# A change to a kernel

A Trainium2 kernel in raw Bass. Each change is traced through the code before it is run; then its result is given, and at the end why.

## The inputs

From the reference program:

~~~python
kernel_name = 'mk_cond_seq_d2_seqx_r4_d69f15'
~~~

The reference program's inputs, by name, type and shape:

~~~text
x: float32 [16, 256, 256]
cond_1024: float32 [16, 256]
condB_cfgscale: float32 [16]
L0_cond_norm_in_w: float32 [256]
L0_cond_pre_w: float32 [256, 256]
L0_cond_harm_w: float32 [256, 16]
L0_cond_harm_b: float32 [256]
L0_cond_style_w: float32 [256, 256]
L0_cond_merge_w: float32 [256, 512]
L0_cond_merge_b: float32 [256]
L0_cond_ffn_w1: float32 [1024, 256]
L0_cond_ffn_b1: float32 [1024]
L0_cond_ffn_w2: float32 [256, 1024]
L0_cond_ffn_b2: float32 [256]
L0_cond_norm_out_w: float32 [256]
L1_cond_W_ada: float32 [256, 256]
L1_cond_b_ada: float32 [256]
L1_cond_ln1_g: float32 [256]
L1_cond_ln1_b: float32 [256]
L1_cond_Wqkv: float32 [3072, 256]
L1_cond_qn_g: float32 [64]
L1_cond_qn_b: float32 [64]
L1_cond_kn_g: float32 [64]
L1_cond_kn_b: float32 [64]
L1_cond_Wout: float32 [256, 1024]
L1_cond_mlp_g: float32 [256]
L1_cond_mlp_b: float32 [256]
L1_cond_Wgate: float32 [8, 256]
L1_cond_fc1s: float32 [8, 1024, 256]
L1_cond_b1s: float32 [8, 1024]
L1_cond_fc2s: float32 [8, 256, 1024]
L1_cond_b2s: float32 [8, 256]
~~~

## The kernel

This version passes the check below. Parts that the changes do not touch are left out, as marked.

~~~python
from contextlib import ExitStack
import numpy as np
import concourse.bass as bass
from concourse import mybir
F32 = mybir.dt.float32
F32R = mybir.dt.float32r
I32 = mybir.dt.int32
U32 = mybir.dt.uint32
ALU = mybir.AluOpType
ACT = mybir.ActivationFunctionType
AX = mybir.AxisListType.X
P = 128
NB, T, D = 16, 256, 256
TT, KT = T // P, D // P
# ... lines 15 to 18 left out
H, HD = 16, 64
HW = H * HD
# ... lines 21 to 26 left out
def live(b):
    return not isinstance(b, int) or 0 <= b < NB
def wait(eng, sem, per, b, n):
    if n <= 0:
        b, n = b - 1, n + per
    if live(b):
        eng.wait_ge(sem, b * per + n)
class Links:
    def __init__(self, eng, sem):
        self.eng, self.sem, self.base, self.n = eng, sem, 0, 0
    def __call__(self, ins):
        ins.then_inc(self.sem, 1)
        self.n += 1
        self.eng.wait_ge(self.sem, self.base + self.n)
    def settle(self):
        self.eng.wait_ge(self.sem, self.base + self.n)
# ... lines 43 to 46 left out
        self.before = self.base + self.n
# ... lines 48 to 52 left out
def rsqrt_op(nc, k, v, y, t):
# ... lines 54 to 56 left out
    if k == 1:
        return vec.tensor_scalar(y.bitcast(I32), t.bitcast(I32), -1.0, float(MAGIC), ALU.mult, ALU.add)
# ... lines 59 to 62 left out
    return vec.scalar_tensor_tensor(y, t, 1.5, y, ALU.add, ALU.mult)
def moments_op(nc, k, stats, mean, var, d):
    vec = nc.vector
    if k == 0:
        return vec.tensor_tensor(d, stats[:, :, 1], stats[:, :, 4], ALU.subtract)
    if k == 1:
        return vec.tensor_tensor(mean, stats[:, :, 1], stats[:, :, 4], ALU.add)
    if k == 2:
        return vec.tensor_tensor(var, stats[:, :, 2], stats[:, :, 5], ALU.add)
# ... lines 72 to 75 left out
    if k == 5:
        return vec.tensor_scalar(var, var, 1.0 / D, LN_EPS, ALU.mult, ALU.add)
    return vec.scalar_tensor_tensor(var, d, 0.25, var, ALU.mult, ALU.add)
# ... lines 79 to 96 left out
def build(nc, a, out):
    top = ExitStack()
    with top:
# ... lines 100 to 103 left out
        banks = [top.enter_context(nc.psum_tensor(f"bank{i}", [P, 512], F32)) for i in range(8)]
# ... lines 105 to 113 left out
        landing, center, wgate = sbuf(top, "landing", [P, 4, H // 2 * T]), sbuf(top, "center", [P, P]), sbuf(top, "wgate", [P, KT, E])
# ... lines 115 to 126 left out
        def load_attention(sp):
            for t, src in ((qk_raw, a["wqk"].rearrange("(m p) n -> p m n", p=P)), (center[:, :], a["center"]),
                           (v_raw, a["wv"].rearrange("(k p) n -> p k n", p=P)), (o_raw, a["wout"].rearrange("(k p) n -> p k n", p=P)),
                           (wgate[:, :, :], a["wgate"].rearrange("(k p) n -> p k n", p=P))):
                sp.dma_start(t, src).then_inc(att_loaded, 16)
# ... lines 132 to 140 left out
def first_block(nc, a, exponent, banks, ident, x1_rows, hbias, cols, target_rows, load_attention, weights, rows_of, sbuf, sems):
# ... lines 142 to 145 left out
    with s:
# ... lines 147 to 152 left out
        with ExitStack() as u:
# ... lines 154 to 169 left out
            def low_part(eng, i):
                hi, lo, at, n, _, _ = pieces[i]
                return eng.tensor_tensor(lo[:, :, :].rearrange("p k n -> p (k n)"), raw[:, at:at + n],
                                         hi[:, :, :].rearrange("p k n -> p (k n)").bitcast(F32), ALU.subtract)
            with nc.Block() as block:
                @block.sync
                def _(sp):
                    for t, src in ((ident[:, :], a["ident"]), (harm[:, :], a["harm"]), (harm_w[:, :], a["harm_w"]),
# ... lines 178 to 182 left out
                        sp.dma_start(t, src).then_inc(consts_in, 16)
# ... lines 184 to 188 left out
                def _(act):
                    for (_, _, at, n, src, k), arrived in zip(pieces, weights_in):
                        act.dma_start(raw[:, at:at + n].rearrange("p (k n) -> p k n", k=k),
                                      src.rearrange("(k p) n -> p k n", p=P)).then_inc(arrived, 16)
# ... lines 193 to 199 left out
                    for (hi, _, at, n, _, _), arrived in zip(pieces, weights_in):
                        act.wait_ge(arrived, 16)
                        nc.scalar.activation(hi[:, :, :].rearrange("p k n -> p (k n)"), raw[:, at:at + n], ACT.Copy).then_inc(hi_done, 1)
# ... lines 203 to 228 left out
                def _(dve):
# ... lines 230 to 240 left out
                    for m in range(KT):
                        link(nc.vector.tensor_scalar(hbias[:, m, :], banks[2][:, m * NB:(m + 1) * NB],
                                                     cols[:, LN1_B + m:LN1_B + m + 1], cols[:, B_ADA + m:B_ADA + m + 1],
                                                     ALU.add, ALU.add))
                    dve.wait_ge(harm_done, 1)
                    for t in range(TT):
                        last = nc.vector.tensor_tensor(gate[:, t, :], banks[1][:, t * D:(t + 1) * D], harm_b[:, :], ALU.add)
# ... lines 248 to 286 left out
        def at(t, step):
            return isinstance(t, int) and t == step
        def steps(eng, step, link=None, per=0):
            for t in range(FIRST, LOOP):
                step(t)
            with eng.Fori(0, LOOPS) as i:
# ... lines 293 to 299 left out
        with nc.Block() as block:
# ... lines 301 to 333 left out
            def _(pe):
                def transposes(bank, src):
                    for k in range(KT):
                        for t in range(TT):
                            last = nc.tensor.transpose(bank[:, k * T + t * P:k * T + (t + 1) * P], src[:, t, k * P:(k + 1) * P], ident[:, :])
# ... lines 339 to 388 left out
                def step(t):
                    old, now, nxt, far, new = t - 1, t, t + 1, t + 2, t + 3
# ... lines 391 to 401 left out
                    if live(old):
                        ffn2(old, 0)
                        ffn2(old, 1)
# ... lines 405 to 434 left out
            def _(act):
                def gelu(b, g):
# ... lines 437 to 444 left out
                    nc.scalar.activation(hid_h[:, 2 * g:2 * g + 2, :], hid[:, 2 * g:2 * g + 2, :], ACT.Copy).then_inc(hid_hi, 1)
                def squares(src, dead, to):
                    for i in range(TT):
                        last = nc.scalar.activation(dead[:, i, :], src[:, i, :], ACT.Square, accum_out=to[:, i:i + 1])
                    return last
                def weight_high(f):
                    act.wait_ge(centered, f + 1)
                    nc.scalar.activation(wq_h[:, f // 4, f % 4 * 512:(f % 4 + 1) * 512], wq_banks[f][:, :], ACT.Copy).then_inc(wq_hi, 1)
                def step(t):
# ... lines 454 to 461 left out
                    if live(new):
                        wait(act, xn_T, 1, new, 1)
                        wait(act, folded, 1, new - 1, 1)
                        for k in range(KT):
                            last = nc.scalar.activation(xnT[:, k, 0:T], xn_bank[:, k * T:(k + 1) * T], ACT.Copy,
# ... lines 467 to 472 left out
                    if live(far):
                        wait(act, xT_in, 16, far, 16)
                        wait(act, mrg_done, 1, nxt, 1)
                        nc.scalar.activation(xT_h[:, :, :], xT[:, :, :], ACT.Copy).then_inc(xT_hi, 1)
# ... lines 477 to 482 left out
                    if live(far):
                        wait(act, bl_T, 1, far, 1)
                        wait(act, mrg_done, 1, nxt, 1)
                        nc.scalar.activation(bl_h[:, :, :].rearrange("p k t -> p (k t)"), bl_bank[:, :], ACT.Copy).then_inc(bl_hi, 1)
                    if live(now):
                        gelu(now, 1)
                    if live(nxt):
                        wait(act, h_T, 1, nxt, 1)
                        wait(act, h_split, 1, now, 1)
                        for k in range(KT):
                            last = nc.scalar.activation(hT[:, k, :], hn_bank[:, k * T:(k + 1) * T], ACT.Copy,
# ... lines 494 to 507 left out
                    if at(t, NB - 3):
                        act.wait_ge(att_loaded, 80)
                        for k in range(KT):
                            nc.scalar.activation(wq_h[:, k, 2 * HW:], v_raw[:, k, :], ACT.Copy).then_inc(wv_hi, 1)
# ... lines 512 to 519 left out
            def _(pool):
                def hidden_low(b, g):
                    wait(pool, hid_hi, G1, b, g + 1)
                    nc.gpsimd.tensor_tensor(hid_l[:, 2 * g:2 * g + 2, :], hid[:, 2 * g:2 * g + 2, :],
                                            hid_h[:, 2 * g:2 * g + 2, :].bitcast(F32), ALU.subtract).then_inc(hid_lo, 1)
                nc.gpsimd.memset(exponent[:, :], -0.5).then_inc(exponent_set, 1)
                pool.wait_ge(exponent_set, 1)
                def step(t):
                    old, now, nxt, far, new, next_ = t - 1, t, t + 1, t + 2, t + 3, t + 4
                    if live(old):
                        hidden_low(old, G1 - 1)
# ... lines 531 to 541 left out
                    if live(old):
                        wait(pool, x_again_in, 16, old, 16)
                        wait(pool, x1_done, 1, old - 1, 1)
                        nc.gpsimd.tensor_tensor(x_b2[:, :, :], x_again[:, :, :], ffn_b2[:, :].unsqueeze(1).to_broadcast([P, TT, D]), ALU.add).then_inc(x_kept, 1)
                    if live(new):
                        wait(pool, padded, 1, new, 1)
                        nc.gpsimd.tensor_tensor(pair[:, :, :], xnT[:, :, 0:T + 2], xnT[:, :, 1:T + 3], ALU.add).then_inc(paired, 1)
                        wait(pool, paired, 1, new, 1)
                        wait(pool, fold_split, 1, new - 1, 1)
                        nc.gpsimd.tensor_tensor(fold[:, :, :], pair[:, :, 0:T], pair[:, :, 2:T + 2], ALU.add).then_inc(folded, 1)
# ... lines 552 to 555 left out
                    if live(far):
                        wait(pool, xT_hi, 1, far, 1)
                        nc.gpsimd.tensor_tensor(xT_l[:, :, :], xT[:, :, :], xT_h[:, :, :].bitcast(F32), ALU.subtract).then_inc(xT_lo, 1)
                    if at(t, NB):
                        pool.wait_ge(a_hi, 1)
                        nc.gpsimd.tensor_tensor(fold_l[:, :, :], fold[:, :, :], fold_h[:, :, :].bitcast(F32), ALU.subtract).then_inc(a_lo, 1)
# ... lines 562 to 566 left out
            def _(dve):
                link = Links(dve, links)
                def split(hi, lo, src):
                    link(nc.vector.tensor_copy(hi, src))
                    return nc.vector.tensor_tensor(lo, src, hi.bitcast(F32), ALU.subtract)
                def weight_low(f):
                    dve.wait_ge(wq_hi, f + 1)
                    hi = wq_h[:, f // 4, f % 4 * 512:(f % 4 + 1) * 512]
                    nc.vector.tensor_tensor(wq_l[:, f // 4, f % 4 * 512:(f % 4 + 1) * 512], wq_banks[f][:, :], hi.bitcast(F32), ALU.subtract).then_inc(wq_lo, 1)
                def step(t):
                    old, now, nxt, far, new, next_ = t - 1, t, t + 1, t + 2, t + 3, t + 4
                    if live(far):
# ... lines 579 to 584 left out
                        for i in range(TT):
                            last = nc.vector.tensor_tensor_reduce(out=junk[:, :], in0=gf[:, i, :], in1=trow_b[:, 0:D], scale=1.0,
                                                                  scalar=0.0, op0=ALU.mult, op1=ALU.add, accum_out=dots[:, i:i + 1])
# ... lines 588 to 592 left out
                    if at(t, NB - 1):
                        dve.wait_ge(spread_out, 1)
                        for n in range(TT):
                            nc.vector.tensor_scalar(x_t[:, n, :], x_t[:, n, :], moment[:, n, 0:1], rstd[:, n:n + 1], ALU.subtract, ALU.mult).then_inc(normed_x, 1)
# ... lines 597 to 602 left out
                    if live(nxt):
                        wait(dve, mrg_done, 1, nxt, 1)
                        wait(dve, hn_done, 1, nxt - 1, 1)
                        nc.vector.tensor_tensor(y[:, :, :], mrg_bank[:, :].rearrange("p (t d) -> p t d", t=TT),
                                                merge_b[:, :].unsqueeze(1).to_broadcast([P, TT, D]), ALU.add).then_inc(y_done, 1)
# ... lines 608 to 610 left out
                    if live(far):
# ... lines 612 to 614 left out
                        link(nc.vector.tensor_scalar(dots[:, :], dots[:, :], trow_b[:, D:D + 1], 1.0, ALU.mult, ALU.add))
                        link(nc.vector.tensor_scalar(mix[:, :], dots[:, :], trow_b[:, D + 1:D + 2], None, ALU.mult))
                        link(nc.vector.tensor_scalar(keep[:, :], mix[:, :], -1.0, 1.0, ALU.mult, ALU.add))
# ... lines 618 to 620 left out
                    if live(nxt):
                        wait(dve, y_squared, 1, nxt, 1)
                        nc.vector.tensor_scalar(y_sums[:, :], y_sums[:, :], 1.0 / D, RMS_EPS, ALU.mult, ALU.add).then_inc(y_ready, 1)
                    if live(far):
                        for i in range(TT):
                            last = nc.vector.scalar_tensor_tensor(blend[:, i, :], trow_b[:, 0:D], mix[:, i:i + 1], gfs[:, i, :], ALU.mult, ALU.add)
# ... lines 627 to 633 left out
                    if live(next_):
                        wait(dve, x_squared, 1, next_, 1)
                        nc.vector.tensor_scalar(x_sums[:, :], x_sums[:, :], 1.0 / D, RMS_EPS, ALU.mult, ALU.add).then_inc(x_ready, 1)
                    if live(far):
                        wait(dve, bl_hi, 1, far, 1)
                        wait(dve, mrg_done, 1, nxt, 1)
                        nc.vector.tensor_tensor(bl_l[:, :, :].rearrange("p k t -> p (k t)"), bl_bank[:, :],
                                                bl_h[:, :, :].rearrange("p k t -> p (k t)").bitcast(F32), ALU.subtract).then_inc(bl_lo, 1)
                    if live(old):
                        wait(dve, ffn2_done, TT, old, TT)
                        wait(dve, x_kept, 1, old, 1)
                        wait(dve, x1_out, 16, old - 1, 16)
                        nc.vector.tensor_tensor(x1[:, :, :], out_bank[:, :].rearrange("p (t d) -> p t d", t=TT), x_b2[:, :, :],
                                                ALU.add).then_inc(x1_done, 1)
# ... lines 648 to 657 left out
                    if at(t, NB - 2):
# ... lines 659 to 665 left out
                        nc.vector.tensor_scalar(var_eps[:, :], moment[:, :, 1], LN_EPS, None, ALU.add).then_inc(spread_in, 1)
                        for k in range(KT):
                            dve.wait_ge(wv_hi, k + 1)
                            nc.vector.tensor_tensor(wq_l[:, k, 2 * HW:], v_raw[:, k, :], wq_h[:, k, 2 * HW:].bitcast(F32), ALU.subtract)
                        weight_low(0)
                        weight_low(1)
                        nc.vector.tensor_scalar(cols[:, QN_G:QN_B + 1], cols[:, QN_G:QN_B + 1], -HD ** -0.5, None, ALU.mult).then_inc(q_scaled, 1)
# ... lines 673 to 681 left out
TR_FILLS = [("x2", 0, 1), ("gates", 0, 3), ("proj", 0, 4), ("qk", 0, 5), ("qk", 1, 6), ("qk", 2, 7), ("h", 0, 8), ("qk", 3, 9),
            ("proj", 1, 10), ("qk", 4, 11), ("qk", 5, 12), ("qk", 6, 13), ("qk", 7, 14)]
TR_LAG = {"h": 2, "proj": -1, "x2": -2, "gates": -2, "qk": 1}
TR_PER = {"h": 1, "proj": TT, "x2": 1, "gates": 1, "qk": 8}
PAIRS = H // 2
# ... lines 687 to 693 left out
OUT_STATS_PAIR, OUT_ROOT_PAIR, OUT_APPLY_PAIR = 7, 1, 2
X2_PAIR = 6
QKC = 4
def pair_at(t, s, lag, odd):
    return (t, s - lag, odd) if s >= lag else (t - 1, s - lag + PAIRS, 1 - odd)
def values_at(t, s, odd):
    if isinstance(t, int) and t == NB - 1:
        return [(t - 1, PAIRS - 1, 1 - odd)] if s == 0 else [(t, s - 2, odd)] if s > 1 else []
    return [pair_at(t, s, 1, odd)]
def taken_at(t, s, odd):
    if isinstance(t, int) and t == NB - 1:
        return [pair_at(t, s, 2, odd)] if s < 2 else [(t, s - 3, odd)] if s > 2 else []
    if isinstance(t, int) and t == NB:
        return [(t - 1, q, 1 - odd) for q in {0: (PAIRS - 3, PAIRS - 2), 2: (PAIRS - 1,)}.get(s, ())]
    return [pair_at(t, s, 2, odd)]
def chunks_at(t, s):
    if s < 0:
        t, s = t - 1, s + PAIRS
    return [(t + 2 if j < AHEAD else t + 1, j) for j in range(len(CHUNKS)) if CHUNK_PAIRS[j] == s]
def fill_at(t, i):
    if i < 0:
        t, i = t - 1, i + 2 * PAIRS
# ... lines 716 to 719 left out
def attention(nc, exponent, weights, rows_of, banks, ident, x1_rows, hbias, cols, x2_rows, logit, out, a, halves, sbuf, sems):
# ... lines 721 to 724 left out
    with s:
# ... lines 726 to 732 left out
        ssq = sbuf(s, "ssq", [P, TT, 2 * H])
        rq, rt = sbuf(s, "rq", [P, TT, 2 * H]), sbuf(s, "rt", [P, 2 * H])
# ... lines 735 to 740 left out
        o_h, o_l = ([sbuf(s, f"o_{p}{i}", [P, HW // P, T], F32R) for i in range(2)] for p in "hl")
        x2 = sbuf(s, "x2", [P, TT, D])
        proj = sbuf(s, "proj", [P, TT, D])
        x2T = proj
        ew_raw = sbuf(s, "ew_raw", [P, 512])
        ew_h, ew_l = (sbuf(s, f"ew_{p}", [P, 512], F32R) for p in "hl")
        tr, chunk_bank, score_bank, pT_bank, o_bank = banks[0], banks[1:3], banks[3:5], banks[5:7], banks[7]
        (x1_again_in, tr_proj, tr_x2, tr_gates, tr_qk, out_proj, out_x2, out_gates, out_qk,
         chunk_done, chunk_out, summed, rooted, normed, scored, lowest, exped, inverted, shared, pT_done, pT_act, pT_dve,
         pv_done, o_hi, o_lo, x2_done, x2_stored, ew_in, ew_hi, ew_lo, ew_stored, out_spread, out_root, out_normed, x2n_stored, wo_hi, wo_lo, links) = sems(
            s, "x1_again_in tr_proj tr_x2 tr_gates tr_qk out_proj out_x2 out_gates out_qk "
               "chunk_done chunk_out summed rooted normed scored lowest exped inverted shared pT_done pT_act pT_dve "
# ... lines 753 to 758 stand in the diff
            while True:
                at -= 1
                if at < 0:
                    at, t = at + len(TR_FILLS), t - 1
                    if isinstance(t, int) and t < -3:
                        return
                n, j, _ = TR_FILLS[at]
                b = t + TR_LAG[n]
                if live(b):
                    eng.wait_ge(drained[n], b * TR_PER[n] + j + 1)
                    return
        def steps(eng, step, link=None, per=0):
            for t in (-2, -1, 0, 1):
                step(t, t % 2)
            with eng.Fori(0, NB // 2 - 3) as i:
# ... lines 774 to 781 left out
        with nc.Block() as block:
            @block.sync
            def _(sp):
                def load_piece(b, c):
                    if c < 2:
                        src = a["fc1s"][bass.ds(b * P, P), c * 512:(c + 1) * 512]
                        dst = ew_raw[:, :]
                    else:
                        src = a["fc2s"][bass.ds(b * (4 * P) + (c - 2) * 2 * P, 2 * P), :].rearrange("(k p) n -> p k n", p=P)
                        dst = ew_raw[:, :].rearrange("p (k n) -> p k n", n=D)
                    sp.dma_start(dst, src).then_inc(ew_in, 16)
                def pieces(b, cs):
                    for c in cs:
                        if live(b):
                            wait(sp, ew_lo, 4, b, c + 1)
                            for n, part in enumerate((ew_h, ew_l)):
                                sp.dma_start(halves[c // 2 * 2 + n][bass.ds(b, 1), :, c % 2 * 512:(c % 2 + 1) * 512].rearrange("s p n -> p (s n)"),
                                             part[:, :].bitcast(F32)).then_inc(ew_stored, 16)
# ... lines 800 to 803 left out
                def step(t, odd):
# ... lines 805 to 810 left out
                    if live(b):
                        wait(sp, tr_x2, 1, b - 1, 1)
                        wait(sp, x2_stored, 16, b - 1, 16)
                        wait(sp, out_normed, TT, b - 1, TT)
                        sp.dma_start(x2[:, :, :], x1_rows[bass.ds(b * T, T), :].rearrange("(t p) d -> p t d", p=P)).then_inc(x1_again_in, 16)
                    pieces(t, (1,))
                    b = t + 3
                    if live(b):
                        wait(sp, tr_h, 1, b - 1, 1)
                        sp.dma_start(x1[:, :, :], x1_rows[bass.ds(b * T, T), :].rearrange("(t p) d -> p t d", p=P)).then_inc(x1_in, 16)
# ... lines 821 to 827 stand in the diff
                sp.wait_ge(x2_stored, 16 * NB)
                sp.wait_ge(x2n_stored, 16 * NB)
                sp.wait_ge(ew_stored, 128 * NB)
            @block.tensor
            def _(pe):
                def scores(t, s, odd):
                    if s == 0:
                        wait(pe, out_qk, 8, t, 8)
                    wait(pe, exped, H, t, 2 * s)
                    for n in range(TT):
                        for side in range(2):
                            r = slice(side * HD, (side + 1) * HD)
                            mm = nc.tensor.matmul(score_bank[side][:, n * T:(n + 1) * T], qT[odd][r, s, n * P:(n + 1) * P],
# ... lines 841 to 843 left out
                def transposes(b, q):
                    if isinstance(b, int) and b == NB - 1:
                        wait(pe, pT_act, PAIRS, b, q)
                        wait(pe, pT_dve, PAIRS, b, q)
                    for side in range(2):
                        wait(pe, shared, H, b, 2 * q + side + 1)
                        for m in range(TT):
                            for n in range(TT):
                                last = nc.tensor.transpose(pT_bank[side][:, m * T + n * P:m * T + (n + 1) * P],
                                                           prob[q % 2 * 2 + side][:, n, m * P:(m + 1) * P], ident[:, :])
                        last.then_inc(pT_done, 1)
# ... lines 855 to 867 stand in the diff
                    wait(pe, o_lo, PAIRS, b, PAIRS)
                    if first(b):
                        pe.wait_ge(wo_lo, 1)
                    tr_free(pe, t, "proj", n)
                    product(nc, tr[:, 0:D], lambda k: (o_h[its][:, k, n * P:(n + 1) * P], o_l[its][:, k, n * P:(n + 1) * P]),
                            lambda k: (wo_h[:, k, :], wo_l[:, k, :]), range(HW // P)).then_inc(tr_proj, 1)
                def project_last(ks, its):
                    for n in range(TT):
                        for k in ks:
                            if n == 0:
# ... lines 878 to 884 stand in the diff
                def chunk(b, j):
                    n, c = CHUNKS[j]
                    if j == 0:
                        wait(pe, a_hi, 1, b, 1)
                        wait(pe, a_lo, 1, b, 1)
                    wait(pe, chunk_out, 12, b, j - 1)
                    product(nc, chunk_bank[j % 2][:, :],
                            lambda k: (a_h[:, k, n * P:(n + 1) * P], a_l[:, k, n * P:(n + 1) * P]),
                            lambda k: (wq_h[:, k, c * 512:(c + 1) * 512], wq_l[:, k, c * 512:(c + 1) * 512]),
                            range(KT)).then_inc(chunk_done, 1)
                def fill(t, i):
                    b, name, j = fill_at(t, i)
                    if name in (None, "proj") or not live(b) or name == "h" and first(b):
                        return
                    if name == "h":
                        wait(pe, normed_x, TT, b, TT)
# ... lines 901 to 907 stand in the diff
                    if name == "h":
                        for k in range(KT):
                            for n in range(TT):
                                last = nc.tensor.transpose(tr[:, k * T + n * P:k * T + (n + 1) * P], x1[:, n, k * P:(k + 1) * P], ident[:, :])
                        last.then_inc(tr_h, 1)
                    if name == "qk":
                        for m in range(4):
                            last = nc.tensor.transpose(tr[:, m * P:(m + 1) * P], raw[:, j, m * P:(m + 1) * P], ident[:, :])
                        last.then_inc(tr_qk, 1)
                    if name == "x2":
                        for k in range(KT):
                            for n in range(TT):
                                last = nc.tensor.transpose(tr[:, k * T + n * P:k * T + (n + 1) * P], x2[:, n, k * P:(k + 1) * P], ident[:, :])
                        last.then_inc(tr_x2, 1)
                    if name == "gates":
                        for n in range(TT):
                            for k in range(KT):
                                last = nc.tensor.matmul(tr[:, n * E:(n + 1) * E], x2T[:, k, n * P:(n + 1) * P], wgate[:, k, :],
                                                        start=(k == 0), stop=(k == KT - 1))
                        last.then_inc(tr_gates, 1)
                def finish(t, its):
# ... lines 929 to 934 stand in the diff
                    project_last((PAIRS - 2,), its)
                    project_last((PAIRS - 1,), its)
                def step(t, odd):
                    if isinstance(t, int) and t == NB:
                        finish(t, 1 - odd)
                        return
                    for s in range(PAIRS):
                        b, q, _ = pair_at(t, s, 1, odd)
# ... lines 943 to 951 left out
                        if name == "proj" and live(c):
                            project(t, c, n, 1 - odd)
                        for b, q, its in values_at(t, s, odd):
                            if live(b):
                                values(b, q, its)
# ... lines 957 to 959 left out
            def _(act):
                def exps(t, s):
                    for side in range(2):
                        at = s % 2 * 2 + side
                        wait(act, lowest, H, t, 2 * s + side + 1)
                        wait(act, pT_done, H, t, 2 * s + side - 3)
                        for n in range(TT):
                            last = nc.scalar.activation(prob[at][:, n, :], score_bank[side][:, n * T:(n + 1) * T], ACT.Exp,
                                                        bias=shift[:, at, n:n + 1], scale=-1.0, accum_out=denom[:, at, n:n + 1])
                        last.then_inc(exped, 1)
                def empty(b, name, j, its):
                    if name is None or not live(b) or name == "h" and first(b):
                        return
                    if name == "h":
                        wait(act, tr_h, 1, b, 1)
                        wait(act, a_lo, 1, b - 1, 1)
                        for k in range(KT):
                            last = nc.scalar.activation(aT[:, k, :], tr[:, k * T:(k + 1) * T], ACT.Identity,
                                                        bias=hbias[:, k, bass.ds(b, 1)], scale=cols[:, LN1_G + k:LN1_G + k + 1])
                        last.then_inc(out_h, 1)
                    if name == "qk":
                        wait(act, tr_qk, 8, b, j + 1)
                        if isinstance(b, int) and b == 1:
                            act.wait_ge(wo_lo, 1)
                        dst, g = (qT, QN_G) if j % 4 < 2 else (kT, KN_G)
# ... lines 985 to 995 stand in the diff
                    if name == "gates":
                        wait(act, tr_gates, 1, b, 1)
                        nc.scalar.activation(logit[:, bass.ds(b * TT, TT), :], tr[:, 0:TT * E].rearrange("p (n e) -> p n e", n=TT), ACT.Copy).then_inc(out_gates, 1)
                def chunk(b, j, odd):
                    n, c = CHUNKS[j]
                    wait(act, chunk_done, 12, b, j + 1)
                    if c < QKC:
                        e = n * QKC + c
                        wait(act, tr_qk, 8, b - 1, e + 1)
                        nc.scalar.activation(raw[:, e, :], chunk_bank[j % 2][:, :], ACT.Copy)
                        wait(act, summed, 8, b, e - 1)
                        nc.scalar.activation(raw_sq[e % 2][:, :], chunk_bank[j % 2][:, :], ACT.Square).then_inc(chunk_out, 1)
                    else:
                        wait(act, pv_done, PAIRS, b - 2, PAIRS)
                        nc.scalar.activation(v[1 - odd][:, n, (c - QKC) * 512:(c - QKC + 1) * 512], chunk_bank[j % 2][:, :], ACT.Copy).then_inc(chunk_out, 1)
                nc.scalar.activation(flat(wo_h[:, :, :]), flat(o_raw), ACT.Copy).then_inc(wo_hi, 1)
                def step(t, odd):
                    for s in range(PAIRS):
                        for b, q, its in taken_at(t, s, odd):
                            if live(b):
# ... lines 1016 to 1022 stand in the diff
                        b, q, _ = pair_at(t, s, 1, odd)
                        if live(b):
                            wait(act, pT_done, H, b, 2 * q + 1)
                            wait(act, pv_done, PAIRS, b, q - 1)
                            nc.scalar.activation(pT[q % 2 * 2][:, :, :].rearrange("p m n -> p (m n)"), pT_bank[0][:, :], ACT.Copy).then_inc(pT_act, 1)
                        if fill_at(t, 2 * s)[1] != "proj":
                            empty(*fill_at(t, 2 * s), 1 - odd)
                        for c, j in chunks_at(t, s):
                            if live(c):
                                chunk(c, j, odd)
                        if fill_at(t, 2 * s)[1] == "proj":
                            empty(*fill_at(t, 2 * s), 1 - odd)
                        if live(t) and s % 2 == 0:
                            wait(act, ew_in, 64, t, 16 * (s // 2 + 1))
                            wait(act, ew_stored, 128, t, 32 * (s // 2))
                            nc.scalar.activation(ew_h[:, :], ew_raw[:, :], ACT.Copy).then_inc(ew_hi, 1)
                steps(act, step)
            @block.gpsimd
            def _(pool):
                def norm(b, i):
                    for n in range(TT):
                        c = i - NORM_SLOT[n]
                        if live(b) and 0 <= c < QKC:
                            if c == 0:
                                wait(pool, rooted, TT, b, n + 1)
                            part = raw[:, n * QKC + c, :].rearrange("p (h d) -> p h d", h=8)
                            nc.gpsimd.tensor_tensor(part, part, rq[:, n, c * 8:(c + 1) * 8].unsqueeze(2).to_broadcast([P, 8, HD]), ALU.mult).then_inc(normed, 1)
                def divide(t, s, side):
                    at = s % 2 * 2 + side
                    wait(pool, inverted, H, t, 2 * s + side + 1)
                    nc.gpsimd.tensor_tensor(prob[at][:, :, :], prob[at][:, :, :], share[:, at, :].unsqueeze(2).to_broadcast([P, TT, T]),
                                            ALU.mult).then_inc(shared, 1)
                pool.wait_ge(wo_hi, 1)
                nc.gpsimd.tensor_tensor(flat(wo_l[:, :, :]), flat(o_raw), flat(wo_h[:, :, :]).bitcast(F32), ALU.subtract).then_inc(wo_lo, 1)
                def step(t, odd):
                    far, new, old = t + 2, t + 1, t - 1
                    for s in range(PAIRS):
                        norm(new, 2 * s)
                        if live(t - 2) and s == OUT_ROOT_PAIR:
                            wait(pool, out_spread, 1, t - 2, 1)
                            nc.gpsimd.tensor_tensor(out_rstd[:, :], out_var[:, :], exponent[:, :].to_broadcast([P, TT]), ALU.pow).then_inc(out_root, 1)
# ... lines 1064 to 1070 stand in the diff
                        if live(t):
                            divide(t, s, 0)
                        if live(far) and not first(far) and s == SPLIT_PAIR:
                            wait(pool, a_hi, 1, far, 1)
                            wait(pool, chunk_done, 12, far - 1, 12)
                            nc.gpsimd.tensor_tensor(a_l[:, :, :], aT[:, :, :], a_h[:, :, :].bitcast(F32), ALU.subtract).then_inc(a_lo, 1)
                        if live(t):
                            divide(t, s, 1)
                        norm(new, 2 * s + 1)
                steps(pool, step)
            @block.vector
            def _(dve):
                link = Links(dve, links)
                def chains(t, i, spot):
                    new, next_ = t + 1, t + 3
                    for n in range(TT):
                        k = (i - SUM_SLOT[n]) * SPOTS + spot
                        if live(new) and 0 <= k <= RSQRT_OPS:
                            if k == 0:
                                wait(dve, summed, 8, new, (n + 1) * QKC)
                                link.note(nc.vector.tensor_scalar(ssq[:, n, :], ssq[:, n, :], 1.0 / HD, LN_EPS, ALU.mult, ALU.add))
# ... lines 1092 to 1103 left out
                        link.note(nc.vector.bn_aggr(moment[:, k, :], stats[:, k, :]))
                    if live(next_) and k == TT:
                        link.settle()
                        nc.vector.tensor_scalar(var_eps[:, :], moment[:, :, 1], LN_EPS, None, ALU.add).then_inc(spread_in, 1)
                    k = spot if i == APPLY_SLOT else -1
                    if live(next_) and 0 <= k < TT:
                        wait(dve, spread_out, 1, next_, 1)
                        nc.vector.tensor_scalar(x1[:, k, :], x1[:, k, :], moment[:, k, 0:1], rstd[:, k:k + 1], ALU.subtract, ALU.mult).then_inc(normed_x, 1)
# ... lines 1112 to 1118 stand in the diff
                        elif part <= 2 * TT:
                            n = part - TT - 1
                            link.note(nc.vector.bn_aggr(out_moment[:, n, :], out_stats[:, n, :]))
# ... lines 1122 to 1128 stand in the diff
                                                ALU.subtract, ALU.mult).then_inc(out_normed, 1)
                def total(b, j):
                    n, c = CHUNKS[j]
                    if live(b) and c < QKC:
                        wait(dve, chunk_out, 12, b, j + 1)
                        nc.vector.tensor_reduce(ssq[:, n, c * 8:(c + 1) * 8], raw_sq[c % 2][:, :].rearrange("p (h d) -> p h d", h=8), AX, ALU.add).then_inc(summed, 1)
                def lowest_of(t, s, side):
                    wait(dve, scored, H, t, 2 * s + side + 1)
                    nc.vector.tensor_reduce(shift[:, s % 2 * 2 + side, :], score_bank[side][:, :].rearrange("p (n m) -> p n m", n=TT), AX, ALU.min).then_inc(lowest, 1)
                def invert(t, s, side):
                    at = s % 2 * 2 + side
                    wait(dve, exped, H, t, 2 * s + side + 1)
                    wait(dve, shared, H, t, 2 * s + side - 3)
                    nc.vector.reciprocal(share[:, at, :], denom[:, at, :]).then_inc(inverted, 1)
                def step(t, odd):
                    far = t + 2
                    for s in range(PAIRS):
                        i = 2 * s
                        before = chunks_at(t, s - 1)
                        if live(t):
                            lowest_of(t, s, 0)
                            lowest_of(t, s, 1)
# ... lines 1151 to 1157 stand in the diff
                        if live(b):
                            wait(dve, pT_done, H, b, 2 * q + 2)
                            wait(dve, pv_done, PAIRS, b, q - 1)
                            nc.vector.tensor_copy(pT[q % 2 * 2 + 1][:, :, :].rearrange("p m n -> p (m n)"), pT_bank[1][:, :]).then_inc(pT_dve, 1)
                        chains(t, i, 0)
                        chains(t, i, 1)
                        for part in range(TT + 1):
                            out_norm(t, s, part)
# ... lines 1166 to 1172 left out
                        if s == OUT_STATS_PAIR:
                            for part in range(TT + 1, 2 * TT + 2):
                                out_norm(t, s, part)
# ... lines 1176 to 1186 left out
                        if live(t) and s % 2 == 1:
                            wait(dve, ew_hi, 4, t, s // 2 + 1)
                            wait(dve, ew_stored, 128, t, 32 * (s // 2))
                            nc.vector.tensor_tensor(ew_l[:, :], ew_raw[:, :], ew_h[:, :].bitcast(F32), ALU.subtract).then_inc(ew_lo, 1)
                steps(dve, step, link, LINKS_ATTENTION)
LINKS_ATTENTION = 60
def experts(nc, a, halves, banks, ident, cols, x2_rows, logit, out, sbuf, sems):
    s = ExitStack()
    with s:
# ... lines 1196 to 1207 left out
        def load_weights(sp, arrived, tiles, parts, e, odd):
            for w, src in zip(tiles, parts):
                sp.dma_start(w[odd][:, :, :].rearrange("p k n -> p (k n)").bitcast(F32).rearrange("p (s c) -> p s c", s=2),
                             src[bass.ds(e * 2, 2), :, :].rearrange("s p c -> p s c")).then_inc(arrived[odd], 16)
# ... lines 1212 to 1215 left out
        with ExitStack() as u:
# ... lines 1217 to 1232 left out
            (loaded, centred, exped, gated, tr_gates, counted, totalled, masked, tr_masks, masks_out, tiles_before, spread_before, ranked,
# ... lines 1234 to 1236 left out
            with nc.Block() as block:
                @block.sync
                def _(sp):
                    for t, src in ((tables[:, :], a["tables"]), (steps32[:, :], a["counts"][:, 0:32]), (steps16[:, :], a["counts"][:, 36 + TILES:52 + TILES]),
                                   (quarter[:, :], a["counts"][:, 32:36]), (token[:, :], a["counts"][:, 36:36 + TILES])):
                        sp.dma_start(t, src).then_inc(loaded, 16)
# ... lines 1243 to 1248 left out
                def _(act):
                    act.wait_ge(centred, 1)
                    nc.scalar.activation(gates[:, :, :], gates[:, :, :], ACT.Exp).then_inc(exped, 1)
# ... lines 1252 to 1279 left out
                def _(dve):
# ... lines 1281 to 1284 left out
                    vec.tensor_tensor(gates[:, :, :], logit[:, :, :], wide(peak), ALU.subtract).then_inc(centred, 1)
                    dve.wait_ge(exped, 1)
                    link(vec.tensor_reduce(denom[:, :], gates[:, :, :], AX, ALU.add))
# ... lines 1288 to 1291 left out
                    vec.tensor_tensor(gate_l[:, :, :], gates[:, :, :], gate_h[:, :, :].bitcast(F32), ALU.subtract)
# ... lines 1293 to 1305 left out
                    with dve.Fori(0, DIGITS // TURN) as i:
                        link.enter(i, 4 * TURN)
                        for n in range(TURN):
                            if n:
                                link.settle()
                            for k in range(1, 4):
                                last = vec.tensor_scalar(junk[:, k - 1, :], by_expert[:, :], trial[:, k:k + 1].bitcast(F32), None, ALU.is_ge, ALU.add,
# ... lines 1313 to 1323 left out
                    for n, (m, test) in enumerate(((above, ALU.is_gt), (tied, ALU.is_equal))):
                        for i in range(2):
                            last = vec.tensor_scalar(m[:, i * P:(i + 1) * P], by_expert[:, i * P:(i + 1) * P], prefix[:, 0:1], None, test, ALU.add,
# ... lines 1327 to 1337 left out
                    vec.scalar_tensor_tensor(flat(tied_at), banks[5][:, 0:2 * P], float(-TOKENS), flat(tied_in), ALU.add, ALU.mult)
                    dve.wait_ge(ranked, 2)
                    link(vec.scalar_tensor_tensor(flat(above_at), banks[4][:, 0:2 * P], float(-TOKENS), flat(above_b), ALU.add, ALU.mult))
                    link(vec.tensor_tensor(flat(slot_i), flat(above_at), flat(tied_at), ALU.add))
# ... lines 1342 to 1366 left out
        def there(e):
            return not isinstance(e, int) or 0 <= e < E
        def first(e):
            return isinstance(e, int) and e == 0
        def wait_e(eng, sem, per, e, n):
            if n <= 0:
                e, n = e - 1, n + per
            if there(e):
                eng.wait_ge(sem, e * per + n)
        def steps(eng, step, link=None, per=0):
            for t in range(-3, 1):
                step(t, t % 2)
            with eng.Fori(0, (E - 3) // 2) as i:
# ... lines 1380 to 1387 left out
        with nc.Block() as block:
            @block.sync
            def _(sp):
                def step(t, odd):
                    e = t + 2
                    if there(t) and there(e):
                        if not isinstance(e, int):
# ... lines 1395 to 1449 left out
            def _(act):
                def step(t, odd):
                    new = t + 1
                    if there(t):
                        act.wait_ge(b1_in, 16)
                        for m in range(G2):
# ... lines 1456 to 1461 left out
                            nc.scalar.activation(hid_h[:, m, :], hid[:, m, :], ACT.Copy).then_inc(hid_hi, 1)
# ... lines 1463 to 1471 left out
            def _(pool):
                holds = Links(pool, held)
                def hold():
                    pool.wait_ge(held, holds.base + holds.n)
                    nc.gpsimd.tensor_tensor(idle[:, 1:2], idle[:, 0:1], idle[:, 0:1], ALU.add).then_inc(held, 1)
# ... lines 1477 to 1479 left out
                def step(t, odd):
# ... lines 1481 to 1488 left out
                    if there(t):
                        wait_e(pool, scattered, 16 * CC, t - 1, 16 * CC)
                        for c in range(CC):
                            wait_e(pool, y_done, CC, t, c + 1)
                            hold()
                            nc.gpsimd.indirect_dma_start(out=out, out_offset=bass.IndirectOffsetOnAxis(ap=index[odd][:, c:c + 1], axis=0),
                                                         in_=yw[:, c, :], in_offset=None, compute_op=ALU.add).then_inc(scattered, 16)
# ... lines 1496 to 1498 left out
            def _(dve):
                link = Links(dve, links)
                vec = nc.vector
                def weigh(t, c, odd):
# ... lines 1503 to 1506 left out
                    link(vec.tensor_tensor(y[:, c:c + 1, :], fc2_bank[c // 2][:, c % 2 * D:(c % 2 + 1) * D].unsqueeze(1), b2[:, bass.ds(t, 1), :], ALU.add))
                    vec.tensor_scalar(yw[:, c, :], y[:, c, :], share[odd][:, c:c + 1], None, ALU.mult).then_inc(y_done, 1)
                def step(t, odd):
                    new, later, latest = t + 1, t + 2, t + 3
                    for m in range(G2):
                        if there(t):
                            wait_e(dve, hid_hi, G2, t, m + 1)
                            wait_e(dve, fc2_done, CC, t - 1, CC)
                            vec.tensor_tensor(hid_l[:, m, :], hid[:, m, :], hid_h[:, m, :].bitcast(F32), ALU.subtract).then_inc(hid_lo, 1)
# ... lines 1516 to 1525 left out
                    if there(later):
# ... lines 1527 to 1530 left out
                        link(vec.tensor_reduce(fields[:, :, :].rearrange("p f c -> p (f c)"), picked[:, :, :], AX, ALU.add))
                        link(vec.tensor_tensor(next_share[:, :], fields[:, 1, :], fields[:, 2, :], ALU.add))
                        vec.tensor_copy(next_index[:, :], fields[:, 0, :]).then_inc(indexed, 1)
                    if there(new):
# ... lines 1535 to 1537 left out
                        vec.tensor_tensor(g_l[:, :, :], gT[:, :, :], g_h[:, :, :].bitcast(F32), ALU.subtract).then_inc(g_split, 1)
# ... lines 1539 to 1565 left out
def laid_out(v):
# ... lines 1567 to 1579 left out
    return {
# ... lines 1581 to 1592 left out
        "center": np.kron(np.eye(2), np.eye(HD) - np.ones((HD, HD)) / HD).astype(np.float32),
# ... lines 1594 to 1610 left out
~~~

## The check

Each version is built for the chip and then run in the instruction-level simulator with its race detector on. The run must end, and the outputs must be finite and agree with the reference within bounds. A version can fail by a data race, a semaphore race, a deadlock, NaN or inf, wrong values, a read of memory that it has not written, or a refusal by the build. The simulator fills memory that was never written with NaN and refuses most reads of bytes that still belong to an earlier tile.

## Change 1, to the kernel above

~~~diff
--- before.py
+++ after.py
@@ -753,6 +753,16 @@
                "pv_done o_hi o_lo x2_done x2_stored ew_in ew_hi ew_lo ew_stored out_spread out_root out_normed x2n_stored wo_hi wo_lo att_links")
         def first(b):
             return isinstance(b, int) and b == 0
+        last_proj = chunk_bank[0], score_bank[0]
+        def closing(b):
+            return isinstance(b, int) and b == NB - 1
+        def values_bank(b, q):
+            return chunk_bank[1] if closing(b) and q % 2 else o_bank
+        def wait_x2(eng, b):
+            if closing(b):
+                wait(eng, out_proj, TT, b, TT)
+            else:
+                wait(eng, x2_done, 1, b, 1)
         drained = {"h": out_h, "proj": out_proj, "x2": out_x2, "gates": out_gates, "qk": out_qk}
         def tr_free(eng, t, name, j):
             at = [f[:2] for f in TR_FILLS].index((name, j))
@@ -821,7 +831,7 @@
                     pieces(t, (2,))
                     b = t - 1
                     if live(b):
-                        wait(sp, x2_done, 1, b, 1)
+                        wait_x2(sp, b)
                         sp.dma_start(out[bass.ds(b * T, T), :].rearrange("(t p) d -> p t d", p=P), x2[:, :, :]).then_inc(x2_stored, 16)
                     pieces(t, (3,))
                 steps(sp, step)
@@ -855,13 +865,13 @@
                 def values(b, q, its):
                     wait(pe, pT_act, PAIRS, b, q + 1)
                     wait(pe, pT_dve, PAIRS, b, q + 1)
-                    wait(pe, o_lo, PAIRS, b, q)
+                    wait(pe, o_lo, PAIRS, b, max(q - 1, 0) if closing(b) else q)
                     if q == 0:
                         wait(pe, chunk_out, 12, b, 12)
                     for m in range(TT):
                         for side in range(2):
                             h = 2 * q + side
-                            last = nc.tensor.matmul(o_bank[side * HD:(side + 1) * HD, 0:T], v[its][:, m, h * HD:(h + 1) * HD],
+                            last = nc.tensor.matmul(values_bank(b, q)[side * HD:(side + 1) * HD, 0:T], v[its][:, m, h * HD:(h + 1) * HD],
                                                     pT[q % 2 * 2 + side][:, m, :], start=(m == 0), stop=(m == TT - 1))
                     last.then_inc(pv_done, 1)
                 def project(t, b, n, its):
@@ -878,7 +888,7 @@
                                 wait(pe, o_lo, PAIRS, NB - 1, k + 1)
                             oh, ol = (o[its][:, k, n * P:(n + 1) * P] for o in (o_h, o_l))
                             for i, (l, r) in enumerate(((oh, wo_h), (oh, wo_l), (ol, wo_h))):
-                                last = nc.tensor.matmul(chunk_bank[n][:, 0:D], l, r[:, k, :], start=(k == 0 and i == 0),
+                                last = nc.tensor.matmul(last_proj[n][:, 0:D], l, r[:, k, :], start=(k == 0 and i == 0),
                                                         stop=(k == PAIRS - 1 and i == 2))
                         if k == PAIRS - 1:
                             last.then_inc(tr_proj, 1)
@@ -901,7 +911,9 @@
                     if name == "qk":
                         wait(pe, normed, 8, b, j + 1)
                     if name == "x2":
-                        wait(pe, x2_done, 1, b, 1)
+                        wait_x2(pe, b)
+                        if closing(b):
+                            wait(pe, out_gates, 1, b - 1, 1)
                     if name == "gates":
                         wait(pe, out_x2, 1, b, 1)
                     tr_free(pe, t, name, j)
@@ -929,6 +941,7 @@
                     fill(t, 1)
                     values(t - 1, PAIRS - 2, its)
                     transposes(t - 1, PAIRS - 1)
+                    wait(pe, exped, H, t - 1, H)
                     project_last(range(PAIRS - 2), its)
                     fill(t, 3)
                     values(t - 1, PAIRS - 1, its)
@@ -985,11 +998,10 @@
                         nc.scalar.activation(dst[its][:, j % 2 * 4:j % 2 * 4 + 4, j // 4 * P:(j // 4 + 1) * P],
                                              tr[:, :].rearrange("p (m n) -> p m n", m=4), ACT.Identity,
                                              bias=cols[:, g + 1:g + 2], scale=cols[:, g:g + 1]).then_inc(out_qk, 1)
-                    if name == "proj":
+                    if name == "proj" and not closing(b):
                         wait(act, tr_proj, TT, b, j + 1)
                         wait(act, tr_gates, 1, b - 1, 1)
-                        src = chunk_bank[j] if isinstance(b, int) and b == NB - 1 else tr
-                        nc.scalar.activation(proj[:, j, :], src[:, 0:D], ACT.Copy).then_inc(out_proj, 1)
+                        nc.scalar.activation(proj[:, j, :], tr[:, 0:D], ACT.Copy).then_inc(out_proj, 1)
                     if name == "x2":
                         wait(act, tr_x2, 1, b, 1)
                         nc.scalar.activation(x2T[:, :, :].rearrange("p k n -> p (k n)"), tr[:, :], ACT.Copy).then_inc(out_x2, 1)
@@ -1016,7 +1028,7 @@
                                 wait(act, pv_done, PAIRS, b, q + 1)
                                 if q == 0:
                                     wait(act, tr_proj, TT, b - 2, TT)
-                                nc.scalar.activation(o_h[its][:, q, :], o_bank[:, 0:T], ACT.Copy).then_inc(o_hi, 1)
+                                nc.scalar.activation(o_h[its][:, q, :], values_bank(b, q)[:, 0:T], ACT.Copy).then_inc(o_hi, 1)
                         empty(*fill_at(t, 2 * s - 1), 1 - odd)
                         if live(t):
                             exps(t, s)
@@ -1064,7 +1076,7 @@
                         if live(t + 3) and s == ROOT_PAIR:
                             wait(pool, spread_in, 1, t + 3, 1)
                             nc.gpsimd.tensor_tensor(rstd[:, :], var_eps[:, :], exponent[:, :].to_broadcast([P, TT]), ALU.pow).then_inc(spread_out, 1)
-                        if live(old) and s == X2_PAIR:
+                        if live(old) and not closing(old) and s == X2_PAIR:
                             wait(pool, out_proj, TT, old, TT)
                             wait(pool, x1_again_in, 16, old, 16)
                             nc.gpsimd.tensor_tensor(x2[:, :, :], proj[:, :, :], x2[:, :, :], ALU.add).then_inc(x2_done, 1)
@@ -1112,7 +1124,7 @@
                 def out_norm(t, s, part):
                     if s == OUT_STATS_PAIR and live(t - 1):
                         if part < TT:
-                            wait(dve, x2_done, 1, t - 1, 1)
+                            wait_x2(dve, t - 1)
                             link.note(nc.vector.bn_stats(out_stats[:, part, :], x2[:, part, :]))
                         elif part == TT:
                             link.settle()
@@ -1122,7 +1134,7 @@
                         else:
                             link.settle()
                             nc.vector.tensor_scalar(out_var[:, :], out_moment[:, :, 1], LN_EPS, None, ALU.add).then_inc(out_spread, 1)
-                    if s == OUT_APPLY_PAIR and live(t - 2) and part < TT:
+                    if s == (1 if closing(t - 1) else OUT_APPLY_PAIR) and live(t - 2) and part < TT:
                         wait(dve, out_root, 1, t - 2, 1)
                         wait(dve, x2n_stored, 16, t - 3, 16)
                         nc.vector.tensor_scalar(x2n[:, part, :], x2[:, part, :], out_moment[:, part, 0:1], out_rstd[:, part:part + 1],
@@ -1151,7 +1163,12 @@
                         for b, q, its in taken_at(t, s, odd):
                             if live(b):
                                 wait(dve, o_hi, PAIRS, b, q + 1)
-                                nc.vector.tensor_tensor(o_l[its][:, q, :], o_bank[:, 0:T], o_h[its][:, q, :].bitcast(F32), ALU.subtract).then_inc(o_lo, 1)
+                                nc.vector.tensor_tensor(o_l[its][:, q, :], values_bank(b, q)[:, 0:T], o_h[its][:, q, :].bitcast(F32), ALU.subtract).then_inc(o_lo, 1)
+                        if closing(t - 1) and s == 3:
+                            wait(dve, x1_again_in, 16, t - 1, 16)
+                            for n in range(TT):
+                                wait(dve, tr_proj, TT, t - 1, n + 1)
+                                nc.vector.tensor_tensor(x2[:, n, :], last_proj[n][:, 0:D], x2[:, n, :], ALU.add).then_inc(out_proj, 1)
                         if live(t):
                             invert(t, s, 0)
                         b, q, _ = pair_at(t, s, 1, odd)
~~~

### Trace

1. Hunks in order.
 - New helpers: `last_proj = chunk_bank[0], score_bank[0]` (banks[1], banks[3]), `closing(b)` (b is the int 15), `values_bank` (banks[2] for odd q of block 15, else banks[7]), `wait_x2` (`out_proj` 32 for block 15, else `x2_done`).
 - sync: the store of x2 uses `wait_x2`.
 - PE `values`: the `o_lo` count becomes `max(q - 1, 0)` for block 15, and the output is `values_bank`.
 - PE `project_last`: output moves from `chunk_bank[n]` to `last_proj[n]`.
 - PE `fill` "x2": `wait_x2`, plus `out_gates` of b-1 for block 15.
 - PE `finish`: a new wait on `exped`.
 - ACT "proj": skipped for block 15. ACT o_h copy reads `values_bank`.
 - Pool: the x2 add is skipped for block 15.
 - DVE: `out_norm` uses `wait_x2`; the apply slot is s=1 at t=16; o_l reads `values_bank`; at t=16, s=3, two adds write x2 from PSUM and raise `out_proj`.

2. Alternating banks. Does a value bank get overwritten before it is drained? `values_at(15, s)` gives q=s-2 for s=2..7 (q 0..5), and `finish` gives q 6 and 7. `taken_at` gives q=s-3 for s=3..7 at t=15 (q 0..4), then t=16 s=0 takes 5 and 6, and s=2 takes 7. `values(15,q)` waits for `o_lo` of q-1 items, that is q-2 and earlier taken, and q-2 is the last user of the same bank. For q=0 and q=1, n=0 turns into block 14 with 8, so banks[7] is free. For q=6 the wait is 5 items (q=4 taken, DVE t=15 s=7); for q=7 it is 6 items (q=5 taken, t=16 s=0). `o_lo` comes after `o_hi`, since DVE waits `wait(dve, o_hi, PAIRS, b, q + 1)`, so both readers are done.

3. Is chunk_bank[1] still wanted by chunks when q=1 writes it? `values(15,0)` has already run `wait(pe, chunk_out, 12, b, 12)`, so all twelve chunks of block 15 were read by ACT; no chunk of block 16 is live. The same line frees chunk_bank[0]. The `raw` copy has no increment but precedes the Square on ACT's FIFO queue. Both banks are free.

4. Score bank reuse. `score_bank[0]` is last read by `lowest_of(15,7,0)` on DVE and `exps(15,7)` on ACT. The exps wait on `lowest`, and the new `wait(pe, exped, H, t - 1, H)` is 256, raised by ACT only. It stands before the first `project_last`, and no scores follow t=15.
 Can that wait hang? `exps(15,7)` needs `pT_done` of 2*7+1-3=12, transposes through q=5, issued by PE at t=15 s=6. It also follows the taking of q=4 on ACT, whose values are issued at t=15 s=6. Nothing after the wait in `finish` is needed, so it closes.

5. Dependency walk of t=16. PE: fill x2(14); values 6; transposes 7; exped; project k=0..5; fill gates(14); values 7; project 6; project 7. ACT s=0 takes q 5 and 6 (`pv_done` 7 items, from values 6), then copies pT for q=7 after transposes 7. DVE s=0 does its half likewise. Project k=5 needs `o_lo` 6, given at DVE s=0. Gates(14) needs `out_x2` 14, which ACT does at s=1 from `tr_x2` raised by the first fill. Values 7 needs both pT copies (s=0). ACT and DVE s=2 take q=7, then project 7 completes. DVE s=3 then gets `tr_proj` 31 and 32. No DVE work at s=3 or later feeds these, so no cycle appears.

6. Does the x2 load for block 15 reach DVE s=3? `sp.dma_start(x2...)` waits on `tr_x2` 14 (PE fill first in `finish`), `x2_stored` 14 and `out_normed` of block 14. The last used to come from DVE s=2 and now comes from s=1, both before s=3. Apply at s=1 needs `out_root` 14, which Pool raises at t=16 s=1 from `out_spread` raised at DVE t=15 s=7. At t=17 `closing(16)` is false, so block 15 applies at s=2, once. The load's exact `b =` line is left out; its printed waits fit this order.

7. x2 hazards. The new add writes `x2[:, n, :]` in place after `wait(dve, x1_again_in, 16, t - 1, 16)`, and that load itself came after the three readers of block 14. Afterwards the store, PE transposes and DVE stats all wait for `out_proj` 32, both halves done; the DVE stats therefore have a completion wait against their own engine's write. The Trainium skill's Vector page warns that the pipeline flush alone does not make a same-engine read-after-write safe; here the semaphore is present.
 Operand legality: one PSUM input, one SBUF input and an SBUF output, which the PSUM page allows for VectorE. The bank read for n=0 (banks[1]) differs from the one PE may still be filling for n=1 (banks[3]), and each `tr_proj` increment sits on its group's last matmul.

8. Two accumulation groups open at once: `project_last` runs n=0 and n=1 for k=0..5, then 6, then 7, with values 7 in between. Banks are 1, 3 and 2, each separate, so the PSUM page's rule that a starting matmul clears bits over its own bank's quadrants touches no partial sum. In one value bank the two sides occupy partitions 0-63 and 64-127, separate quadrants.

9. `out_proj` now has two incrementers. ACT raises it to 30 for blocks 0..14; DVE raises 31 and 32. Could a wait for 30 be met by DVE? Pool waits 30 before `x2_done` 14; PE's `tr_free` at fill x2(14) walks back to ("proj",1) of t=15, block 14, value 30. DVE's add follows `x1_again_in` 15, which follows `tr_x2` 14, which follows both those waits. ACT's increments therefore precede DVE's in order, and every wait for 32 needs both DVE adds. No ambiguity.

10. Waits lost with the removed ACT "proj" of block 15. It waited `tr_gates` 14 because `x2T = proj`; no write to proj remains there. At t=17 ACT writes x2T after `tr_x2` 15, and gates(14), its last reader, is complete because PE waited `out_gates` 14. It also mattered for `tr`: `tr_free` for x2(15) finds ("proj",1) of block 15, now raised by DVE, which says nothing of ACT having read gates(14) out of `tr`. The added `wait(pe, out_gates, 1, b - 1, 1)` covers exactly that, value 15.

11. Remaining `x2_done` users: PE, sync and DVE all went through `wait_x2`; no printed plain wait for block 15 is left. Symbolic b makes `closing` false, and Fori covers t=2..11, where no block reaches 15 under any of these lags. DVE's links gain or lose no entry, so `LINKS_ATTENTION` still matches.

12. Weighing. Banks, the x2 chain, the mixed semaphore and the deadlock walk all closed. The riskiest new access is PE's x2(15) transpose into `tr` after the ACT drain disappeared, and `wait(pe, out_gates, 1, b - 1, 1)` closes it; next is score_bank[0], closed by the `exped` wait. The forecast is that the version passes.

Verdict before the run: it passes the check (chance of passing: 88 in 100).

### Result

The version passed the check. It also gave the right result on a Trainium2 chip.

## Why change 1 passed

A near version failed with a data race:

~~~text
PsumBankConflict: PSUM bank conflict (core 0): PE WRITE(bank0) and the earlier Activation READ(bank0) both use PSUM bank 0, partitions 0-31, and nothing orders them: the earlier instruction is Activation instruction #1781 and engine PE is only synchronized with Activation instructions through #1780.
Prior Instruction I-8583 : ACT Activation wait:S[tr_gates]>=15 out=[dt.float32@logit_set+224:[[256, 128], [1, 16]]] in=[dt.float32@bank0_set:[[512, 128], [1, 16]], 0, 1, 0] func=ActivationFunctionType.Copy  update:S[out_gates]++1
[cut]
~~~

From that version to this one:

~~~diff
--- before.py
+++ after.py
@@ -913,4 +913,6 @@
                     if name == "x2":
                         wait_x2(pe, b)
+                        if closing(b):
+                            wait(pe, out_gates, 1, b - 1, 1)
                     if name == "gates":
                         wait(pe, out_x2, 1, b, 1)
~~~

The easiest place to break was the shared bank `tr` (banks[0]). The old kernel let block 15's `"proj"` copies run on ACT, behind the copy of gates(14) out of `tr`. PE's `tr_free` before x2(15) walks back to ("proj", 1) of block 15 and waits for `out_proj` 32. While ACT raised that value, its in-order queue meant gates(14) had been read. This change makes DVE raise 31 and 32, so the same wait no longer covers ACT's read of gates(14).

The near version lacked only `wait(pe, out_gates, 1, b - 1, 1)` under `closing(b)`. Its message names the pair's memory: an ACT read of bank 0 that waits `tr_gates` at 15 and raises `out_gates`, which is the gates(14) copy, against a PE write of bank 0, likely the first x2(15) transpose. PE was synchronized with ACT only through #1780, one short of #1781. The added line waits for `out_gates` 15 and so covers that read.

The deciding rule, from the message and the PSUM page: two engines' accesses to one bank and quadrant need an ordering, whatever the addresses.

The trace in hindsight. The forecast was right. Step 10 decided it: it saw that `tr_free` for x2(15) now rests on a DVE increment and that `out_gates` 15 replaces the lost ACT order. The near version's message confirms this exact hazard. Recounted: `o_lo` 5 and 6 items for values 6 and 7, `exped` 16 × 16 = 256, `pT_done` 12 from six transposed pairs, and `out_proj` 30, then 31 and 32. The pass settles in the simulator the score bank reuse, the two incrementers of `out_proj` and the absence of a cycle at t=16; the chip run gave the right result too. Step 6 rested in part on the left-out `b =` line of the x2 load, and step 11 on printed waits only.

To carry over. When a drain moves from one engine to another but keeps its semaphore, check each wait on that semaphore for reads it used to cover through the old engine's queue order, above all reads of the same PSUM bank.
